# A change to a kernel

A Trainium2 kernel in raw Bass. Each change is traced through the code before it is run; then its result is given, and at the end why.

## The inputs

From the reference program:

~~~python
kernel_name = 'mk_flamingo_gated_d2_seqx_r4_8be546'
~~~

The reference program's inputs, by name, type and shape:

~~~text
x: float32 [4, 512, 256]
ctx_1024: float32 [4, 512, 256]
mask_BxS2_bf1: bool [4, 512]
g_xattn: float32 [2]
g_ffn: float32 [2]
L0_xattn_Wq: float32 [256, 256]
L0_xattn_bq: float32 [256]
L0_xattn_Wk: float32 [256, 256]
L0_xattn_bk: float32 [256]
L0_xattn_Wv: float32 [256, 256]
L0_xattn_bv: float32 [256]
L0_xattn_Wp: float32 [256, 256]
L0_xattn_bp: float32 [256]
L0_ffn_gate_w: float32 [8, 256]
L0_ffn_lb_bias: float32 [8]
L0_ffn_expert_gate_w: float32 [8, 128, 256]
L0_ffn_expert_up_w: float32 [8, 128, 256]
L0_ffn_expert_down_w: float32 [8, 256, 128]
L0_ffn_shared_gate_w: float32 [256, 256]
L0_ffn_shared_up_w: float32 [256, 256]
L0_ffn_shared_down_w: float32 [256, 256]
L1_xattn_w_sim: float32 [768]
L1_xattn_b_sim: float32 [1]
L1_xattn_W_qv: float32 [1024, 256]
L1_xattn_b_qv: float32 [256]
L1_ffn_w_gate: float32 [1024, 256]
L1_ffn_w_up: float32 [1024, 256]
L1_ffn_w_down: float32 [256, 1024]
~~~

## The kernel

This version passes the check below. Parts that the changes do not touch are left out, as marked.

~~~python
from contextlib import ExitStack
import concourse.bass as bass
from concourse import mybir
from concourse.alu_op_type import AluOpType as ALU
ACT = mybir.ActivationFunctionType
F32 = mybir.dt.float32
BF16 = mybir.dt.bfloat16
U8 = mybir.dt.uint8
U16 = mybir.dt.uint16
AX_X = mybir.AxisListType.X
ds = bass.ds
P = 128
B = 4
S = 512
D = 256
DC = D // P
QT = S // P
T = B * QT
H = 16
# ... lines 20 to 22 left out
STEPS = B * NG
E = 8
I = 128
# ... lines 26 to 29 left out
EPS = 1e-5
BIG = 1e30
HPAD = 32
XROWS = 32
# ... lines 34 to 38 left out
Q1, Q2, Q3 = slice(0, 3), slice(3, 5), slice(5, 6)
K1, K2, K3 = slice(1, 6, 2), slice(2, 5, 2), slice(0, 1)
# ... lines 41 to 64 left out
            v = v.rearrange("p (a b c) -> p a b c", a=shape[0], b=shape[1])
        views.append(v)
    return views
def row_statistics(nc, sb, sem, per, tag, halves=False):
    st, x_sb = per["st"], per["x"]
    tmp = sb("lntmp" + tag, [P, 4, T], F32)
    mean = sb("mean" + tag, [P, T], F32)
    rstd = sb("rstd" + tag, [P, T], F32)
    power = sb("power" + tag, [P, T], F32)
# ... lines 74 to 102 stand in the diff
            "power": ctx.enter_context(nc.sbuf_tensor("norm_power" + tag, [P, QT], F32))}
    for n in ("steps", "power_ready", "stats_done", "centred", "normed"):
        norm[n] = ctx.enter_context(nc.semaphore(n + tag))
    return norm
def normalise_batch(pool, per, norm, b):
    st, x_sb, tmp, steps = per["st"], per["x"], norm["tmp"], norm["steps"]
    own = slice(b * QT, (b + 1) * QT)
    ready = 5 * b
    if b == 0:
        pool.memset(norm["power"][:, :], -0.5).then_inc(norm["power_ready"], 1)
        pool.wait_ge(norm["power_ready"], 1)
    pool.wait_ge(norm["stats_done"], (b + 1) * QT)
    pool.tensor_tensor(tmp[:, 0, own], st[:, own, 1], st[:, own, 4], ALU.subtract)
    pool.tensor_tensor(tmp[:, 1, own], st[:, own, 1], st[:, own, 4], ALU.add)
    pool.tensor_tensor(tmp[:, 2, own], st[:, own, 2], st[:, own, 5], ALU.add).then_inc(steps, 1)
    pool.wait_ge(steps, ready + 1)
    pool.tensor_tensor(tmp[:, 3, own], tmp[:, 0, own], tmp[:, 0, own], ALU.mult)
    pool.tensor_scalar(tmp[:, 4, own], tmp[:, 1, own], -0.5, None, ALU.mult)
    pool.tensor_scalar(tmp[:, 5, own], tmp[:, 2, own], 1.0 / D, None, ALU.mult).then_inc(steps, 1)
    pool.wait_ge(steps, ready + 2)
    pool.tensor_scalar(tmp[:, 6, own], tmp[:, 3, own], 0.25, EPS, ALU.mult, ALU.add).then_inc(steps, 1)
    pool.wait_ge(steps, ready + 3)
    pool.tensor_tensor(tmp[:, 7, own], tmp[:, 5, own], tmp[:, 6, own], ALU.add).then_inc(steps, 1)
    pool.wait_ge(steps, ready + 4)
    pool.tensor_tensor(tmp[:, 8, own], tmp[:, 7, own], norm["power"][:, 0:QT], ALU.pow).then_inc(steps, 1)
    pool.wait_ge(steps, ready + 5)
    tiles = range(b * QT, (b + 1) * QT)
    for t in tiles:
        last = pool.tensor_scalar(norm["tile"](t), x_sb[:, t, :], 1.0, tmp[:, 4, t:t + 1], ALU.mult, ALU.add)
    last.then_inc(norm["centred"], 1)
    pool.wait_ge(norm["centred"], b + 1)
# ... lines 134 to 158 stand in the diff
    id16 = c16[:, B_ID:B_ID + P]
    cos = c32[:, C_COS:C_SIN].rearrange("p (q d) -> p q d", q=QT)
    sin = c32[:, C_SIN:C_TRI].rearrange("p (q d) -> p q d", q=QT)
    preset = c16[:, B_PRE:C16].rearrange("p (h r) -> p h r", r=XROWS)
    with ExitStack() as ctx:
        sb = lambda n, s, d: ctx.enter_context(nc.sbuf_tensor(n, s, d))
        ps = lambda n, s, d: ctx.enter_context(nc.psum_tensor(n, s, d))
        sem = lambda n: ctx.enter_context(nc.semaphore(n))
        wq, wk, wv = (sb(n, [P, DC, D], F32) for n in ("wq", "wk", "wv"))
        bqk = sb("bqk", [P, 2 * D], F32)
        bv = sb("bv", [P, D], F32)
# ... lines 170 to 172 left out
        qkb = sb("qkb", [P, 2, 2 * H, HD], F32)
        rope2 = sb("rope2", [P, 2 * H, HD], F32)
        qkr = sb("qkr", [P, 2, 2 * H, HD], F32)
        rest = sb("rest", [P, 2 * H, HD], F32)
        stack = sb("stack", [P, 2, 2 * H, P], BF16)
        mbias = sb("mbias", [P, T], F32)
        mean, rstd, rstd_ready, ln_vector, ln_pool = row_statistics(nc, sb, sem, per, "A", halves=True)
        ps_st = [ps(f"ps_st{i}", [P, 8, P], BF16) for i in range(4)]
# ... lines 181 to 186 stand in the diff
        vb_done, mask_done = sem("vb_done"), sem("mask_done")
        rope_half, rope_done, rest1_done = sem("rope_half"), sem("rope_done"), sem("rest1_done")
        part1_done, part2_done, part3_done = sem("part1_done"), sem("part2_done"), sem("part3_done")
        stackT_done, stackT_v, stackT_a = sem("stackT_done"), sem("stackT_v"), sem("stackT_a")
        block = ctx.enter_context(nc.Block())
        va_v = va[:, :, :].rearrange("p s (k j d) -> p s k j d", k=QT, j=G)
        parts = lambda u, first: stack[:, u, first:first + H, 0:96].rearrange("p h (s d) -> p h s d", d=HD)
        def stack_out(copy, dst, i, n):
            at = (n // QT) * H + 8 * (i % 2)
# ... lines 196 to 225 stand in the diff
                dve.tensor_copy(vm, m.broadcast_to([P, B, NG, G]))
            def normalise(n):
                wait(dve, xT_done, n)
                dve.tensor_scalar(xn[:, :], x_sb[:, ds(n, 1), :], mean[:, ds(n, 1)], rstd[:, ds(n, 1)],
                                  ALU.subtract, ALU.mult).then_inc(xn_ready, 1)
            def third_part(n, u):
                dve.wait_ge(part2_done, n + 1)
                for first, slot, src in ((0, Q3, Q2), (H, K3, K2)):
                    last = dve.tensor_tensor(parts(u, first)[:, :, slot.start, :], rest[:, first:first + H, :],
                                             parts(u, first)[:, :, src.start, :], ALU.subtract)
                dve.tensor_copy(stack[:, u, H:2 * H, 96 + MASK_ROW],
# ... lines 237 to 242 left out
            def projections(n, u):
                dve.wait_ge(proj_done, n + 1)
                wait(dve, rope_done, n - 1)
                dve.tensor_tensor(qkb[:, u, :, :], ps_qk[:, :].rearrange("p (h d) -> p h d", d=HD),
                                  bqk[:, :].rearrange("p (h d) -> p h d", d=HD), ALU.add).then_inc(qk_copied, 1)
                out = va_v[:, ds((n // QT) * NG, NG), ds(n % QT, 1), :, 0:HD].rearrange("p g k j d -> p (g k) j d")
                heads = lambda v: v[:, :].rearrange("p (g j d) -> p g j d", g=NG, j=G)
                dve.tensor_tensor(out, heads(ps_v), heads(bv), ALU.add).then_inc(vb_done, 1)
                dve.wait_ge(vb_done, n + 1)
                dve.tensor_scalar(out, out, per["mask"][:, ds(n, 1)], None, ALU.mult).then_inc(v_copied, 1)
# ... lines 253 to 255 left out
                dve.tensor_copy(xnT[:, u, :, :], ps_T[:, :, :]).then_inc(xT_copied, 1)
            def step(n, u):
                if live(n):
                    projections(n, u)
                if live(n + 1):
                    transposed(n + 1, 1 - u)
                if live(n + 2):
                    normalise(n + 2)
                if live(n - 3):
# ... lines 265 to 273 stand in the diff
            def first_part(n, u):
                act.wait_ge(rope_done, n + 1)
                wait(act, stackT_done, 4 * (n - 1))
                for first, slots in ((0, Q1), (H, K1)):
                    src = qkr[:, u, first:first + H, :].rearrange("p h (o d) -> p h o d", o=1)
                    last = act.copy(parts(u, first)[:, :, slots, :], src.broadcast_to([P, H, 3, HD]))
                last.then_inc(part1_done, 1)
            def second_part(n, u):
                act.wait_ge(rest1_done, n + 1)
                for first, slots in ((0, Q2), (H, K2)):
                    src = rest[:, first:first + H, :].rearrange("p h (o d) -> p h o d", o=1)
                    last = act.copy(parts(u, first)[:, :, slots, :], src.broadcast_to([P, H, 2, HD]))
                last.then_inc(part2_done, 1)
            def stack_copy(n):
                for i in (2, 3):
                    act.wait_ge(stackT_done, 4 * n + i + 1)
                    last = stack_out(act.copy, ks, i, n)
                last.then_inc(stackT_a, 1)
            def step(n, u):
                if live(n):
                    first_part(n, u)
                if live(n - 1):
# ... lines 296 to 305 stand in the diff
                wait(pool, rest1_done, n - 1)
                c = cos[:, ds(n % QT, 1), :].broadcast_to([P, 2 * H, HD])
                s = sin[:, ds(n % QT, 1), :]
                lo, hi = slice(0, HD // 2), slice(HD // 2, HD)
                pool.tensor_tensor(qkr[:, u, :, :], qkb[:, u, :, :], c, ALU.mult)
                pool.tensor_tensor(rope2[:, :, lo], qkb[:, u, :, hi], s[:, :, lo].broadcast_to([P, 2 * H, HD // 2]),
                                   ALU.mult)
                pool.tensor_tensor(rope2[:, :, hi], qkb[:, u, :, lo], s[:, :, hi].broadcast_to([P, 2 * H, HD // 2]),
                                   ALU.mult).then_inc(rope_half, 1)
                pool.wait_ge(rope_half, n + 1)
                pool.tensor_tensor(qkr[:, u, :, :], qkr[:, u, :, :], rope2[:, :, :], ALU.add).then_inc(rope_done, 1)
            def first_rest(n, u):
                pool.wait_ge(part1_done, n + 1)
                wait(pool, part3_done, n)
                for first, slot in ((0, Q1), (H, K1)):
                    last = pool.tensor_tensor(rest[:, first:first + H, :], qkr[:, u, first:first + H, :],
                                              parts(u, first)[:, :, slot.start, :], ALU.subtract)
                last.then_inc(rest1_done, 1)
            def step(n, u):
                if live(n):
                    rope(n, u)
                if live(n - 1):
                    first_rest(n - 1, 1 - u)
            schedule(pool, step)
        @block.tensor
        def _(pe):
            def stack_transposes(n, u):
                pe.wait_ge(part3_done, n + 1)
                for i in range(4):
# ... lines 335 to 338 left out
                    for h in range(8):
                        last = pe.transpose(ps_st[i][:, h, :], stack[:, u, 8 * i + h, :], id16)
# ... lines 341 to 343 left out
                wait(pe, xT_copied, n)
                for c in range(DC):
                    last = pe.transpose(ps_T[:, c, :], xn[:, c * P:(c + 1) * P], id32)
                last.then_inc(xT_done, 1)
            def projections(n, u):
                pe.wait_ge(xT_copied, n + 1)
                wait(pe, v_copied, n)
                pe.wait_ge(ctx_in[u], (n // 2 + 1) * 16)
                for out, src, w in ((ps_qk[:, 0:D], xnT, wq), (ps_qk[:, D:2 * D], ctxT, wk), (ps_v[:, :], ctxT, wv)):
# ... lines 353 to 359 stand in the diff
                if live(n):
# ... lines 361 to 367 stand in the diff
    with ExitStack() as ctx:
        sb = lambda n, s, d: ctx.enter_context(nc.sbuf_tensor(n, s, d))
        ps = lambda n, s, d: ctx.enter_context(nc.psum_tensor(n, s, d))
        sem = lambda n: ctx.enter_context(nc.semaphore(n))
        prob = sb("prob", [P, 2, G, S], F32)
        vst = sb("vst", [P, 2, QT, G * HPAD], F32)
        mx = sb("mx", [P, 2, QT, G], F32)
        minus = sb("minus", [P, QT, G], F32)
        mrest = sb("mrest", [P, 2, QT, G], F32)
# ... lines 377 to 390 left out
        block = ctx.enter_context(nc.Block())
        o32 = qs[:, :, :].rearrange("p h s -> p (h s)").bitcast(F32).rearrange("p (s c) -> p s c", s=STEPS)
        @block.sync
        def _(sp):
            sp.dma_start(bp[:, :], a["bp"].to_broadcast([P, D])).then_inc(bp_in, 16)
        @block.tensor
        def _(pe):
# ... lines 398 to 454 left out
        def _(dve):
            def maxima(f, u):
                wait(dve, split_done, f - 1)
                for idx in range(16):
                    dve.wait_ge(scored, f * 16 + idx + 1)
                    dve.tensor_reduce(mx[:, u, idx // G, idx % G:idx % G + 1], ps_f[idx % 2][:, :], AX_X,
                                      ALU.max).then_inc(max_done, 1)
            maxima(0, 0)
            maxima(1, 1)
            with dve.Fori(1, STEPS // 2) as half_f0:
                f0 = 2 * half_f0
                for u in range(2):
                    maxima(f0 + u, u)
        @block.gpsimd
        def _(pool):
# ... lines 470 to 475 left out
            def split(s, u):
# ... lines 477 to 481 left out
                pool.tensor_tensor(mrest[:, 0, :, :], mx[:, u, :, :], out[:, :, :, 0], ALU.add).then_inc(split1, 1)
# ... lines 483 to 485 left out
                pool.tensor_tensor(mrest[:, 1, :, :], mrest[:, 0, :, :], out[:, :, :, 1], ALU.add).then_inc(split1, 1)
# ... lines 487 to 493 left out
            def bias(t):
# ... lines 495 to 499 left out
                pool.tensor_tensor(xs, xs, gated[:, :], ALU.add).then_inc(gated_done, 1)
            pool.tensor_tensor(coef[:, :], per["mask"][:, :], per["gates"][:, 0:1].broadcast_to([P, T]), ALU.mult)\
# ... lines 502 to 515 left out
        def _(act):
# ... lines 517 to 545 left out
def phase_project(nc, a, per, norm, qs, loads):
    x_sb, st = per["x"], per["st"]
    id32 = per["c32"][:, C_ID:C_ID + P]
    o32 = qs[:, :, :].rearrange("p h s -> p (h s)").bitcast(F32).rearrange("p (s c) -> p s c", s=STEPS)
    with ExitStack() as ctx:
        sb = lambda n, s, d: ctx.enter_context(nc.sbuf_tensor(n, s, d))
        ps = lambda n, s, d: ctx.enter_context(nc.psum_tensor(n, s, d))
        sem = lambda n: ctx.enter_context(nc.semaphore(n))
# ... lines 554 to 556 left out
        on = sb("on", [P, QT, D], F32)
# ... lines 558 to 565 left out
        block = ctx.enter_context(nc.Block())
        @block.sync
        def _(sp):
            sp.dma_start(wp[:, :, :], a["wp"]).then_inc(wp_in, 16)
            for dst, src, arrived in loads:
                sp.dma_start(dst, src).then_inc(arrived, 16)
        @block.scalar
        def _(act):
            def stage_sums(s, u):
                wait(act, t_done, s - 1)
                act.copy(stage[:, u, :], o32[:, ds(s, 1), 0:S].rearrange("p o c -> p (o c)")).then_inc(staged, 1)
            def transposed(b):
                for i in range(2):
                    act.wait_ge(oT_done, b * 2 + i + 1)
                    last = act.copy(onT[:, :, i * 2 * P:(i + 1) * 2 * P], ps_o[i][:, :, :])
                last.then_inc(oT_ready, 1)
            for g in range(NG):
                stage_sums(g, g % 2)
            stage_sums(NG, 0)
            stage_sums(NG + 1, 1)
            transposed(0)
            with act.Fori(1, B - 1) as b:
                stage_sums(b * NG + 2, 0)
                stage_sums(b * NG + 3, 1)
                stage_sums(b * NG + 4, 0)
                stage_sums(b * NG + 5, 1)
                transposed(b)
            stage_sums(STEPS - 2, 0)
            stage_sums(STEPS - 1, 1)
            transposed(B - 1)
        @block.tensor
        def _(pe):
# ... lines 598 to 637 left out
        def _(pool):
            for b in range(B - 1):
                normalise_batch(pool, per, norm, b)
        @block.vector
        def _(dve):
# ... lines 643 to 652 left out
            def residual(b):
                for h in range(2):
                    k = b * 2 + h
                    dve.wait_ge(y_done, k + 1)
                    for q in range(2):
                        xs = x_sb[:, ds(b * QT + 2 * h + q, 1), :].rearrange("p o d -> p (o d)")
                        last = dve.scalar_tensor_tensor(out=xs, in0=ps_y[h][:, q, :],
                                                        scalar=coef[:, ds(b * QT + 2 * h + q, 1)],
                                                        in1=xs, op0=ALU.mult, op1=ALU.add)
                    last.then_inc(y_used, 1)
                    dve.wait_ge(y_used, k + 1)
                    for q in range(2):
                        dve.bn_stats(st[:, ds(b * QT + 2 * h + q, 1), :].rearrange("p o d -> p (o d)"),
                                     x_sb[:, ds(b * QT + 2 * h + q, 1), :].rearrange("p o d -> p (o d)"))\
# ... lines 667 to 674 left out
def phase_experts(nc, a, per, norm, xT_all, scratch, nselT, up, down, w32, wjunk, wabs, up_in, w32_in):
    x_sb, c32, c16 = per["x"], per["c32"], per["c16"]
    id32 = c32[:, C_ID:C_ID + P]
    id16 = c16[:, B_ID:B_ID + P]
    order = list(range(E, NX)) + list(range(E))
    with ExitStack() as ctx:
        sb = lambda n, s, d: ctx.enter_context(nc.sbuf_tensor(n, s, d))
        ps = lambda n, s, d: ctx.enter_context(nc.psum_tensor(n, s, d))
        sem = lambda n: ctx.enter_context(nc.semaphore(n))
# ... lines 684 to 717 left out
        block = ctx.enter_context(nc.Block())
        @block.sync
        def _(sp):
            sp.dma_start(lb[:, :], a["lb"].to_broadcast([P, E])).then_inc(small_in, 16)
            sp.dma_start(skip[:, :, :].bitcast(U16), a["skip"]).then_inc(skip_in, 16)
            sp.wait_ge(pads, 1)
            sp.dma_start(gw[:, :, 0:E], a["gate_w"]).then_inc(small_in, 16)
        @block.gpsimd
        def _(pool):
            pool.memset(gw[:, :, :], 0.0).then_inc(pads, 1)
            pool.memset(ones[:, :], 1.0).then_inc(pads, 1)
            normalise_batch(pool, per, norm, B - 1)
            pool.memset(nsel[:, :, E:P], 0.0).then_inc(pads, 1)
            pool.wait_ge(mean_ready, 1)
            pool.wait_ge(up_in, 16 * (NX + 1))
            for e in range(E):
                pool.tensor_scalar(down[:, e, :], down[:, e, :], most[:, 2, e:e + 1], None, ALU.mult)\
                    .then_inc(scaled, 1)
        @block.tensor
        def _(pe):
# ... lines 738 to 815 left out
        def _(act):
            for k in range(2 * B):
                act.wait_ge(xT_done, k + 1)
                act.copy(xT_all[:, :, k * 2 * P:(k + 1) * 2 * P], ps_T[k % 2]).then_inc(kept, 1)
            act.wait_ge(lg_copied, 1)
            act.activation(score[:, :, :], logits[:, :, :], ACT.Sigmoid).then_inc(score_done, 1)
            def silu(c, k):
                act.wait_ge(gu_done, c * NX + k + 1)
                act.activation(sg[:, k % 2, :], ps_g[k % 2][:, :], ACT.Silu).then_inc(silu_done, 1)
            with act.Fori(0, B - 1) as c:
                for k in range(NX):
                    silu(c, k)
            act.wait_ge(w32_in, 16 * 3)
            for k in range(NX):
                silu(B - 1, k)
                if 1 <= k <= 3:
                    wait(act, abs_done, k - 1)
                    act.activation(wjunk, w32[:, k - 1, :], ACT.Abs, accum_out=wabs[:, k - 1:k]).then_inc(abs_done, 1)
        @block.vector
        def _(dve):
# ... lines 836 to 840 left out
            def residual(c):
                dve.wait_ge(h_used, (c + 1) * NX)
                for i in range(2):
                    xs = x_sb[:, ds(c * QT + 2 * i, 2), :]
                    dve.scalar_tensor_tensor(out=xs, in0=ps_y[i][:, :, :], scalar=per["gates"][:, 2:3], in1=xs,
                                             op0=ALU.mult, op1=ALU.add).then_inc(y_used, 1)
                dve.wait_ge(y_used, 2 * c + 2)
                for i in range(QT):
                    dve.bn_stats(per["st"][:, ds(c * QT + i, 1), :].rearrange("p o d -> p (o d)"),
                                 x_sb[:, ds(c * QT + i, 1), :].rearrange("p o d -> p (o d)"))
# ... lines 851 to 855 left out
            dve.tensor_copy(tri[:, :, :], c32[:, C_TRI:C_TRI + E * E].rearrange("p (e f) -> p e f", f=E))
# ... lines 857 to 860 left out
            for b in range(B):
                last = dve.tensor_tensor(logits[:, b * QT:(b + 1) * QT, :], ps_lg[:, :, HPAD * b:HPAD * b + E],
                                         lb[:, :].rearrange("p (o e) -> p o e", o=1).broadcast_to([P, QT, E]), ALU.add)
# ... lines 864 to 866 left out
            own = score[:, :, :].rearrange("p t (e o) -> p t e o", o=1).broadcast_to([P, T, E, E])
            before = tri[:, :, :].rearrange("p (o e) f -> p o e f", o=1).broadcast_to([P, T, E, E])
            dve.tensor_tensor(beats[:, :, :, :], other, own, ALU.is_gt)
            link(dve.tensor_tensor(ties[:, :, :, :], other, own, ALU.is_equal))
            link(dve.tensor_tensor(ties[:, :, :, :], ties[:, :, :, :], before, ALU.mult))
            link(dve.tensor_tensor(beats[:, :, :, :], beats[:, :, :, :], ties[:, :, :, :], ALU.add))
            hidden(0, 0, True)
            link(dve.tensor_reduce(rank[:, :, :], beats[:, :, :, :], AX_X, ALU.add))
# ... lines 875 to 879 left out
            link(dve.tensor_reduce(total[:, 0, :], weight, AX_X, ALU.add))
            link(dve.tensor_scalar(total[:, 1, :], total[:, 0, :], 1e-8, None, ALU.add))
# ... lines 882 to 890 left out
            dve.tensor_reduce(sums[:, :, :], both[:, :, :, :], AX_X, ALU.add).then_inc(sums_ready, 1)
# ... lines 892 to 903 left out
def phase_coattend(nc, a, per, ffn, free, ctok, ctxT, wqv, w32, wabs, wq16, wstat, ctx_in):
    x_sb, c32 = per["x"], per["c32"]
    id32 = c32[:, C_ID:C_ID + P]
    with ExitStack() as ctx:
        sb = lambda n, s, d: ctx.enter_context(nc.sbuf_tensor(n, s, d))
        ps = lambda n, s, d: ctx.enter_context(nc.psum_tensor(n, s, d))
        sem = lambda n: ctx.enter_context(nc.semaphore(n))
# ... lines 911 to 923 left out
        own = sb("own", [P, QT], F32)
# ... lines 925 to 931 left out
        mean, rstd, rstd_ready, ln_vector, ln_pool = row_statistics(nc, sb, sem, per, "C")
# ... lines 933 to 949 left out
        block = ctx.enter_context(nc.Block())
        @block.sync
        def _(sp):
            sp.dma_start(wsim[:, :, :], a["wsim"]).then_inc(w_in, 16)
            sp.dma_start(w1[:, :], a["w1"].to_broadcast([P, D])).then_inc(w_in, 16)
            sp.dma_start(bsim[:, :], a["bsim"].to_broadcast([P, 1])).then_inc(w_in, 16)
            sp.dma_start(bqv[:, :], a["bqv"].to_broadcast([P, D])).then_inc(w_in, 16)
# ... lines 957 to 963 left out
        def _(pe):
# ... lines 965 to 1013 left out
            def features(b, v, q):
# ... lines 1015 to 1019 left out
                cols = slice(q * P, (q + 1) * P)
# ... lines 1021 to 1059 left out
        def _(dve):
            def normalise(b, v):
                for q in range(QT):
                    n = b * QT + q
                    dve.tensor_scalar(e[:, v, q, :], x_sb[:, ds(n, 1), :].rearrange("p o d -> p (o d)"),
                                      mean[:, ds(n, 1)], rstd[:, ds(n, 1)], ALU.subtract, ALU.mult)\
                       .then_inc(e_ready, 1)
            def transposed(b, v):
# ... lines 1068 to 1071 left out
                for c in range(DC):
                    last = dve.tensor_scalar(sT[:, c, :], eT[:, v, c, :], wsim[:, 1, c:c + 1],
                                             wsim[:, 0, c:c + 1], ALU.mult, ALU.add)
# ... lines 1075 to 1079 left out
            def own_part(b, v):
                for q in range(QT):
                    last = dve.tensor_tensor_reduce(out=junk[:, q, :], in0=e[:, v, q, :], in1=w1[:, :], scale=1.0,
                                                    scalar=0.0, op0=ALU.mult, op1=ALU.add,
                                                    accum_out=own[:, q:q + 1])
                last.then_inc(own_done, 1)
            def sim_maxima(b):
                dve.wait_ge(max_ready, (b + 1) * QT)
                dve.wait_ge(own_done, b + 1)
                dve.tensor_tensor(z[:, 0, :], own[:, :], nmax[:, :], ALU.subtract).then_inc(z_half, 1)
                dve.wait_ge(z_half, b + 1)
                dve.tensor_scalar(z[:, 1, :], z[:, 0, :], bsim[:, 0:1], None, ALU.add).then_inc(z_ready, 1)
# ... lines 1092 to 1104 left out
            def pooled_weights(b):
# ... lines 1106 to 1110 left out
                for c in range(DC):
                    last = dve.scalar_tensor_tensor(out=wx[:, c, :], in0=wqv[:, 3, c, :], scalar=hc[:, c:c + 1],
                                                    in1=wqv[:, 0, c, :], op0=ALU.mult, op1=ALU.add)
                last.then_inc(wx_ready, 1)
            def residual(b, q):
                n = b * QT + q
                dve.wait_ge(out_done, n + 1)
                dve.tensor_tensor(yb[:, q % 2, :], ps_T[q % 2][:, 0, :], bqv[:, :], ALU.add).then_inc(biased, 1)
                dve.wait_ge(biased, n + 1)
                xs = x_sb[:, ds(n, 1), :].rearrange("p o d -> p (o d)")
                dve.scalar_tensor_tensor(out=xs, in0=yb[:, q % 2, :], scalar=per["gates"][:, 1:2], in1=xs,
                                         op0=ALU.mult, op1=ALU.add).then_inc(out_used, 1)
                dve.wait_ge(out_used, n + 1)
                dve.bn_stats(per["st"][:, ds(n, 1), :].rearrange("p o d -> p (o d)"), xs)\
# ... lines 1125 to 1150 left out
            ln_vector(dve)
            dve.wait_ge(rstd_ready, 2)
# ... lines 1153 to 1164 left out
        def _(act):
            with act.Fori(0, B) as b:
                for q in range(QT):
                    n = b * QT + q
                    act.wait_ge(max_ready, n + 1)
                    act.activation(att[:, q, :], ps_S[q % 2][:, :], ACT.Exp, bias=nmax[:, q:q + 1],
                                   accum_out=lsum[:, q:q + 1]).then_inc(exp_done, 1)
                for q in range(QT):
                    n = b * QT + q
                    act.wait_ge(attT_done, n + 1)
                    if q > 1:
                        act.wait_ge(q_done, n - 1)
                    act.copy(attT[:, q % 2, :, :], ps_A[:, :, :]).then_inc(attT_ready, 1)
                act.wait_ge(nz_ready, b + 1)
                act.activation(ez[:, :], z[:, 1, :], ACT.Exp, bias=nz[:, 0:1], accum_out=ezs[:, 0:1])\
                   .then_inc(ez_ready, 1)
        @block.gpsimd
        def _(pool):
            pool.memset(ones[:, :], 1.0).then_inc(ones_ready, 1)
            ln_pool(pool)
            def quantise_weights(i):
                pool.tensor_scalar(w32[:, i, :], w32[:, i, :], wstat[:, 3 + i:4 + i], MAGIC, ALU.mult, ALU.add)\
                    .then_inc(quant, 1)
                pool.wait_ge(quant, 3 * i + 1)
                pool.tensor_scalar(w32[:, i, :], w32[:, i, :], MAGIC + 1.0, MAGIC - 1.0, ALU.min, ALU.max)\
                    .then_inc(quant, 1)
                pool.wait_ge(quant, 3 * i + 2)
                pool.tensor_scalar(wq16[:, i, :], w32[:, i, :], 1.0, -MAGIC, ALU.mult, ALU.add).then_inc(quant, 1)
            for b in range(B):
                pool.wait_ge(z_ready, b + 1)
                pool.partition_all_reduce(z[:, 2, :], z[:, 1, :], P, bass.bass_isa.ReduceOp.max)\
                    .then_inc(zmax_ready, 1)
                for q in range(QT):
                    pool.wait_ge(qT_ready, b * QT + q + 1)
                    cols = slice(q * P, (q + 1) * P)
                    pool.tensor_tensor(ehT[:, b % 2, :, cols], eT[:, b % 2, :, cols], hqT[:, b % 2, :, cols],
                                       ALU.mult).then_inc(eh_ready, 1)
                if b:
                    normalise_batch(pool, per, ffn, b - 1)
                if b == 0:
                    pool.wait_ge(wstat_step, 2)
                if b < 3:
                    quantise_weights(b)
def phase_bitffn(nc, per, ffn, xn, free, wq16, wstat, out):
    x_sb, c16 = per["x"], per["c16"]
    id16 = c16[:, B_ID:B_ID + P]
    wg, wu = (wq16[:, i, :].rearrange("p (c n) -> p c n", c=DC) for i in range(2))
    wd = wq16[:, 2, :].rearrange("p (c n) -> p c n", c=IC)
    with ExitStack() as ctx:
        sb = lambda n, s, d: ctx.enter_context(nc.sbuf_tensor(n, s, d))
        ps = lambda n, s, d: ctx.enter_context(nc.psum_tensor(n, s, d))
        sem = lambda n: ctx.enter_context(nc.semaphore(n))
# ... lines 1217 to 1237 left out
        block = ctx.enter_context(nc.Block())
        ABS, AMAX, INV, SX, AG, AU = range(6)
        @block.sync
        def _(sp):
            ov = out.rearrange("b (q p) d -> p (b q) d", p=P)
            with sp.Fori(0, T) as n:
                sp.wait_ge(y_used, n + 1)
                sp.dma_start(ov[:, ds(n, 1), :], x_sb[:, ds(n, 1), :]).then_inc(stored, 16)
            sp.wait_ge(stored, 16 * T)
        @block.gpsimd
        def _(pool):
            def quantise(n, u):
                if n % QT == 0:
                    pool.wait_ge(scales_ready, n // QT + 1)
                pool.tensor_scalar(xr[:, u, :], xn[:, n, :], amax[:, SX, n:n + 1], MAGIC, ALU.mult, ALU.add)\
                    .then_inc(xr_done, 1)
                pool.wait_ge(xr_done, n + 1)
                wait(pool, xT_done, n - 1)
                pool.tensor_scalar(xq[:, u, :], xr[:, u, :], 1.0, -MAGIC, ALU.mult, ALU.add).then_inc(xq_ready, 1)
            def rounded(n, u):
                pool.wait_ge(r_ready, n + 1)
                wait(pool, hT_done, n - 1)
                pool.tensor_scalar(hq[:, u, :], r[:, u, :], 1.0, -MAGIC, ALU.mult, ALU.add).then_inc(hq_ready, 1)
            quantise(0, 0)
            quantise(1, 1)
            normalise_batch(pool, per, ffn, B - 1)
            for n in range(T + 1):
                if n + 2 < T:
                    quantise(n + 2, n % 2)
                if n:
                    rounded(n - 1, 1 - n % 2)
        @block.vector
        def _(dve):
            def scales(b):
                own = slice(b * QT, (b + 1) * QT)
                dve.wait_ge(ffn["normed"], b + 1)
                dve.tensor_reduce(amax[:, ABS, own], xn[:, own, :], AX_X, ALU.max, apply_absolute_value=True)\
                   .then_inc(scale_step, 1)
                dve.wait_ge(scale_step, 3 * b + 1)
                dve.tensor_scalar(amax[:, AMAX, own], amax[:, ABS, own], 1e-5, None, ALU.max).then_inc(scale_step, 1)
                dve.wait_ge(scale_step, 3 * b + 2)
                dve.reciprocal(amax[:, INV, own], amax[:, AMAX, own])
                dve.tensor_scalar(amax[:, AG, own], amax[:, AMAX, own], wstat[:, 0:1], 1.0 / 127.0, ALU.mult, ALU.mult)
                dve.tensor_scalar(amax[:, AU, own], amax[:, AMAX, own], wstat[:, 1:2], 1.0 / 127.0, ALU.mult, ALU.mult)\
                   .then_inc(scale_step, 1)
                dve.wait_ge(scale_step, 3 * b + 3)
                dve.tensor_scalar(amax[:, SX, own], amax[:, INV, own], 127.0, None, ALU.mult).then_inc(scales_ready, 1)
# ... lines 1285 to 1305 left out
            def residual(n, u):
                dve.wait_ge(y_done, n + 1)
                xs = x_sb[:, ds(n, 1), :].rearrange("p o d -> p (o d)")
                dve.scalar_tensor_tensor(out=xs, in0=ps_y[u][:, :], scalar=ys[:, ds(n, 1)], in1=xs,
                                         op0=ALU.mult, op1=ALU.add).then_inc(y_used, 1)
# ... lines 1311 to 1319 left out
            dve.tensor_scalar(gd[:, 0:1], wstat[:, 2:3], per["gates"][:, 3:4], 1.0 / 127.0, ALU.mult, ALU.mult)
# ... lines 1321 to 1324 left out
        def _(act):
            def silu(n, u):
                act.wait_ge(gate_done, n + 1)
                wait(act, t_ready, n - 1)
                act.activation(sg[:, u, :], ps_g[:, :], ACT.Silu, scale=amax[:, AG, ds(n, 1)]).then_inc(silu_done, 1)
            def rounding(n, u):
                act.wait_ge(f_ready, n + 1)
                wait(act, hq_ready, n - 1)
                act.activation(r[:, u, :], t[:, u, :], ACT.Copy, scale=hs[:, u, 3:4], bias=MAGIC).then_inc(r_ready, 1)
            def transposed(n, u):
                act.wait_ge(hT_done, n + 1)
                wait(act, y_done, n - 1)
                act.copy(hqT[:, u, :, :], ps_h[:, :, :]).then_inc(hT_ready, 1)
            def step(n, u):
                if live(n):
                    silu(n, u)
                if live(n - 1):
                    rounding(n - 1, 1 - u)
                if live(n - 2):
                    transposed(n - 2, u)
            schedule(act, step)
        @block.tensor
        def _(pe):
# ... lines 1348 to 1353 left out
            def gate_up(n, u):
                pe.wait_ge(xT_ready, n + 1)
                for out_, w, used, done in ((ps_g, wg, silu_done, gate_done), (ps_u, wu, t_ready, up_done)):
                    wait(pe, used, n)
                    for half in range(2):
                        cols = slice(half * 512, half * 512 + 512)
# ... lines 1360 to 1385 left out
            schedule(pe, step)
def build(nc, a, out, stop=99):
    outer = ExitStack()
    with outer:
        sb = lambda n, s, d: outer.enter_context(nc.sbuf_tensor(n, s, d))
        per = {
            "x": sb("x", [P, T, D], F32), "st": sb("st", [P, T, 6], F32),
            "c32": sb("c32", [P, C32], F32), "c16": sb("c16", [P, C16], BF16),
            "mask_u8": sb("mask_u8", [P, T], U8), "mask": sb("mask", [P, T], F32),
# ... lines 1395 to 1401 stand in the diff
        with ExitStack() as inner:
            va = inner.enter_context(nc.sbuf_tensor("va", [P, STEPS, QT * G * (HD + 1)], F32))
            phase_prepare(nc, a, per, qs, ks, va)
            phase_attend(nc, a, per, qs, ks, va)
        wabs = sb("wabs", [P, 3], F32)
        late = ks[:, :, :].rearrange("p h s -> p (h s)").bitcast(F32)
        cuts = [0, T * D, 2 * T * D, 2 * T * D + 4 * DC * D, 2 * T * D + 4 * DC * D + 6 * INNER]
        ctok, ctxT, wqv, w32 = (late[:, lo:hi] for lo, hi in zip(cuts, cuts[1:]))
        ctok = ctok.rearrange("p (t d) -> p t d", d=D)
# ... lines 1411 to 1413 left out
        with ExitStack() as ctx:
            sbb = lambda n, s, d: ctx.enter_context(nc.sbuf_tensor(n, s, d))
# ... lines 1416 to 1422 left out
            loads += [(w32[:, i, :], a[n], arrived["weights"]) for i, n in enumerate(("wg", "wu", "wd"))]
            queries = qs[:, :, :].rearrange("p h s -> p (h s)").bitcast(F32)
            halves = queries.rearrange("p (s a d) -> p s a d", s=STEPS, d=D)
            moe = batch_norm_state(nc, ctx, "_moe", lambda t: halves[:, T // 2 + t // 2, 2 + t % 2, :])
            phase_project(nc, a, per, moe, qs, loads)
            if stop > 1:
# ... lines 1429 to 1431 left out
                phase_experts(nc, a, per, moe, xT_all, scratch, nselT, up, down, w32, wjunk, wabs, arrived["experts"],
                              arrived["weights"])
        if stop > 2:
            with ExitStack() as ctx:
                sbc = lambda n, s, d: ctx.enter_context(nc.sbuf_tensor(n, s, d))
# ... lines 1437 to 1444 left out
        if stop <= 3:
            with ExitStack() as ctx:
                st = ctx.enter_context(nc.semaphore("st"))
                block = ctx.enter_context(nc.Block())
                @block.sync
                def _(sp):
                    sp.dma_start(out.rearrange("b (q p) d -> p (b q) d", p=P), per["x"][:, :, :]).then_inc(st, 16)
                    sp.wait_ge(st, 16)
def constants():
    import numpy as np
    c32 = np.zeros((P, C32), np.float32)
    c32[:, C_ID:C_ID + P] = np.eye(P)
# ... lines 1457 to 1461 left out
    c32[:, C_COS:C_SIN] = cos.reshape(QT, P, HD).transpose(1, 0, 2).reshape(P, -1)
    c32[:, C_SIN:C_TRI] = sin.reshape(QT, P, HD).transpose(1, 0, 2).reshape(P, -1)
    c32[:, C_TRI:C_TRI + E * E] = np.tril(np.ones((E, E)), -1).reshape(1, -1)
    c16 = np.zeros((P, C16), np.float32)
    c16[:, B_ID:B_ID + P] = np.eye(P)
# ... lines 1467 to 1470 left out
    c16[:, B_PRE:C16] = pre.reshape(1, -1)
# ... lines 1472 to 1475 left out
    return c32, bits(c16), bits(skip)
def layout(inputs):
# ... lines 1478 to 1485 left out
    a["mask"] = np.ascontiguousarray(i["mask_BxS2_bf1"].reshape(T, P).T).view(np.uint8)
    a["gates"] = row(np.concatenate([i["g_xattn"], i["g_ffn"]]))
    a["wq"], a["wk"], a["wv"] = (chunks(i[f"L0_xattn_W{n}"].T) for n in "qkv")
    a["bqk"] = row(np.concatenate([i["L0_xattn_bq"], i["L0_xattn_bk"]]))
    a["bv"], a["bp"] = row(i["L0_xattn_bv"]), row(i["L0_xattn_bp"])
# ... lines 1491 to 1495 left out
    a["up"] = np.ascontiguousarray(np.stack([gate, up], 1).reshape(NX, 2, I, DC, P).transpose(0, 4, 1, 3, 2))
# ... lines 1497 to 1505 left out
    a["c32"], a["c16"], a["skip"] = constants()
# ... lines 1507 to 1520 left out
~~~

## The check

Each version is built for the chip and then run in the instruction-level simulator with its race detector on. The run must end, and the outputs must be finite and agree with the reference within bounds. A version can fail by a data race, a semaphore race, a deadlock, NaN or inf, wrong values, a read of memory that it has not written, or a refusal by the build. The simulator fills memory that was never written with NaN and refuses most reads of bytes that still belong to an earlier tile.

## Change 1, to the kernel above

~~~diff
--- before.py
+++ after.py
@@ -74,29 +74,33 @@
     chain = sem("ln_chain" + tag)
     var_ready = sem("var_ready" + tag)
     rstd_ready = sem("rstd_ready" + tag)
-    def vector(dve):
+    def vector(dve, i=0, tiles=(0, T)):
+        own = slice(*tiles)
+        steps = (4 if halves else 3) * i
         if halves:
-            for t in range(T):
+            for t in range(*tiles):
                 last = dve.bn_stats(st[:, t, :], x_sb[:, t, :])
             last.then_inc(chain, 1)
-            dve.wait_ge(chain, 1)
-        n = int(halves)
-        dve.tensor_tensor(tmp[:, 0, :], st[:, :, 1], st[:, :, 4], ALU.subtract)
-        dve.tensor_tensor(tmp[:, 1, :], st[:, :, 1], st[:, :, 4], ALU.add)
-        dve.tensor_tensor(tmp[:, 2, :], st[:, :, 2], st[:, :, 5], ALU.add).then_inc(chain, 1)
-        dve.wait_ge(chain, n + 1)
-        dve.tensor_tensor(tmp[:, 3, :], tmp[:, 0, :], tmp[:, 0, :], ALU.mult)
-        dve.tensor_scalar(mean[:, :], tmp[:, 1, :], 0.5, None, ALU.mult).then_inc(chain, 1)
-        dve.wait_ge(chain, n + 2)
-        dve.tensor_scalar(tmp[:, 0, :], tmp[:, 3, :], 0.25, EPS, ALU.mult, ALU.add).then_inc(chain, 1)
-        dve.wait_ge(chain, n + 3)
-        dve.scalar_tensor_tensor(out=tmp[:, 1, :], in0=tmp[:, 2, :], scalar=1.0 / D, in1=tmp[:, 0, :],
+            steps += 1
+            dve.wait_ge(chain, steps)
+        dve.tensor_tensor(tmp[:, 0, own], st[:, own, 1], st[:, own, 4], ALU.subtract)
+        dve.tensor_tensor(tmp[:, 1, own], st[:, own, 1], st[:, own, 4], ALU.add)
+        dve.tensor_tensor(tmp[:, 2, own], st[:, own, 2], st[:, own, 5], ALU.add).then_inc(chain, 1)
+        dve.wait_ge(chain, steps + 1)
+        dve.tensor_tensor(tmp[:, 3, own], tmp[:, 0, own], tmp[:, 0, own], ALU.mult)
+        dve.tensor_scalar(mean[:, own], tmp[:, 1, own], 0.5, None, ALU.mult).then_inc(chain, 1)
+        dve.wait_ge(chain, steps + 2)
+        dve.tensor_scalar(tmp[:, 0, own], tmp[:, 3, own], 0.25, EPS, ALU.mult, ALU.add).then_inc(chain, 1)
+        dve.wait_ge(chain, steps + 3)
+        dve.scalar_tensor_tensor(out=tmp[:, 1, own], in0=tmp[:, 2, own], scalar=1.0 / D, in1=tmp[:, 0, own],
                                  op0=ALU.mult, op1=ALU.add).then_inc(var_ready, 1)
-    def pool(pool_):
-        pool_.memset(power[:, :], -0.5).then_inc(rstd_ready, 1)
-        pool_.wait_ge(rstd_ready, 1)
-        pool_.wait_ge(var_ready, 1)
-        pool_.tensor_tensor(rstd[:, :], tmp[:, 1, :], power[:, :], ALU.pow).then_inc(rstd_ready, 1)
+    def pool(pool_, i=0, tiles=(0, T)):
+        own = slice(*tiles)
+        if i == 0:
+            pool_.memset(power[:, :], -0.5).then_inc(rstd_ready, 1)
+            pool_.wait_ge(rstd_ready, 1)
+        pool_.wait_ge(var_ready, i + 1)
+        pool_.tensor_tensor(rstd[:, own], tmp[:, 1, own], power[:, own], ALU.pow).then_inc(rstd_ready, 1)
     return mean, rstd, rstd_ready, vector, pool
 def batch_norm_state(nc, ctx, tag, tile):
     norm = {"tile": tile, "tmp": ctx.enter_context(nc.sbuf_tensor("norm_tmp" + tag, [P, 9, T], F32)),
@@ -134,25 +138,6 @@
     for t in tiles:
         last = pool.tensor_scalar(norm["tile"](t), norm["tile"](t), tmp[:, 8, t:t + 1], 0.0, ALU.mult, ALU.add)
     last.then_inc(norm["normed"], 1)
-def phase_load(nc, a, per):
-    with ExitStack() as ctx:
-        sem = lambda n: ctx.enter_context(nc.semaphore(n))
-        loaded, gates = sem("loaded"), sem("gates")
-        block = ctx.enter_context(nc.Block())
-        @block.sync
-        def _(sp):
-            xv = a["x"].rearrange("b (q p) d -> p (b q) d", p=P)
-            for b in range(B):
-                sp.dma_start(per["x"][:, 4 * b:4 * b + 4, :], xv[:, 4 * b:4 * b + 4, :]).then_inc(loaded, 16)
-            sp.wait_ge(loaded, 16 * (B + 3))
-        @block.scalar
-        def _(act):
-            act.dma_start(per["gates_raw"][:, :], a["gates"].to_broadcast([P, 4])).then_inc(gates, 16)
-            act.dma_start(per["c32"][:, :], a["c32"]).then_inc(loaded, 16)
-            act.dma_start(per["c16"][:, :].bitcast(U16), a["c16"]).then_inc(loaded, 16)
-            act.dma_start(per["mask_u8"][:, :], a["mask"]).then_inc(loaded, 16)
-            act.wait_ge(gates, 16)
-            act.activation(per["gates"][:, :], per["gates_raw"][:, :], ACT.Tanh)
 def phase_prepare(nc, a, per, qs, ks, va):
     x_sb, c32, c16 = per["x"], per["c32"], per["c16"]
     id32 = c32[:, C_ID:C_ID + P]
@@ -181,6 +166,8 @@
         ps_T = ps("ps_T", [P, DC, P], F32)
         ps_qk = ps("ps_qk", [P, 2 * D], F32)
         ps_v = ps("ps_v", [P, D], F32)
+        first_x_in, x_in, consts, masks, gates = (sem("first_x_in"), sem("x_in"), sem("consts"), sem("masks"),
+                                                  sem("gates_in"))
         weights, ctx_in = sem("weights"), [sem("ctx_in0"), sem("ctx_in1")]
         xn_ready, xT_done, xT_copied = sem("xn_ready"), sem("xT_done"), sem("xT_copied")
         proj_done, qk_copied, v_copied = sem("proj_done"), sem("qk_copied"), sem("v_copied")
@@ -196,30 +183,36 @@
             return copy(dst[:, ds(at, 8), ds((n % QT) * P, P)], ps_st[i][:, :, :])
         @block.sync
         def _(sp):
+            xv = a["x"].rearrange("b (q p) d -> p (b q) d", p=P)
+            def load_x(b):
+                sp.dma_start(x_sb[:, QT * b:QT * (b + 1), :], xv[:, QT * b:QT * (b + 1), :])\
+                  .then_inc(x_in if b else first_x_in, 16)
+            load_x(0)
             for w, n in ((wq, "wq"), (wk, "wk"), (wv, "wv")):
                 sp.dma_start(w[:, :, :], a[n]).then_inc(weights, 16)
-            sp.dma_start(bqk[:, :], a["bqk"].to_broadcast([P, 2 * D])).then_inc(weights, 16)
-            sp.dma_start(bv[:, :], a["bv"].to_broadcast([P, D])).then_inc(weights, 16)
             def load(n, u):
                 wait(sp, proj_done, n - 1)
                 sp.dma_start(ctxT[:, u, :, :], a["ctxT"][ds(n, 1), :, :, :]).then_inc(ctx_in[u], 16)
             load(0, 0)
             load(1, 1)
+            for b in range(1, B):
+                load_x(b)
             with sp.Fori(1, T // 2) as half_n0:
                 n0 = 2 * half_n0
                 for u in range(2):
                     load(n0 + u, u)
         @block.vector
         def _(dve):
-            for u in range(2):
-                dve.tensor_copy(stack[:, u, :, 96:128], preset)
+            dve.wait_ge(first_x_in, 16)
+            ln_vector(dve, 0, (0, QT))
+            dve.wait_ge(masks, 16)
             dve.tensor_copy(per["mask"][:, :], per["mask_u8"][:, :]).then_inc(mask_done, 1)
             dve.wait_ge(mask_done, 1)
             dve.tensor_scalar(mbias[:, :], per["mask"][:, :], BIG, -BIG, ALU.mult, ALU.add).then_inc(mask_done, 1)
-            ln_vector(dve)
-            dve.wait_ge(rstd_ready, 2)
             dve.wait_ge(mask_done, 2)
-            dve.wait_ge(weights, 16 * 5)
+            dve.wait_ge(consts, 16 * 2)
+            for u in range(2):
+                dve.tensor_copy(stack[:, u, :, 96:128], preset)
             for k in range(QT):
                 m = per["mask"][:, k:T:QT].rearrange("p (b g j) -> p b g j", g=1, j=1)
                 vm = va_v[:, :, k, :, HD].rearrange("p (b g) j -> p b g j", b=B)
@@ -265,9 +258,14 @@
                     stack_copy(n - 3)
                 if live(n - 2):
                     third_part(n - 2, u)
+            dve.wait_ge(rstd_ready, 2)
             normalise(0)
             transposed(0, 0)
             normalise(1)
+            dve.wait_ge(x_in, 16 * (B - 1))
+            ln_vector(dve, 1, (QT, T))
+            dve.wait_ge(rstd_ready, 3)
+            dve.wait_ge(weights, 16 * 5)
             schedule(dve, step)
         @block.scalar
         def _(act):
@@ -296,10 +294,20 @@
                     second_part(n - 1, 1 - u)
                 if live(n - 2):
                     stack_copy(n - 2)
+            act.dma_start(per["gates_raw"][:, :], a["gates"].to_broadcast([P, 4])).then_inc(gates, 16)
+            act.dma_start(c32[:, :], a["c32"]).then_inc(consts, 16)
+            act.dma_start(c16[:, :].bitcast(U16), a["c16"]).then_inc(consts, 16)
+            act.dma_start(per["mask_u8"][:, :], a["mask"]).then_inc(masks, 16)
+            act.dma_start(bqk[:, :], a["bqk"].to_broadcast([P, 2 * D])).then_inc(weights, 16)
+            act.dma_start(bv[:, :], a["bv"].to_broadcast([P, D])).then_inc(weights, 16)
+            act.wait_ge(gates, 16)
+            act.activation(per["gates"][:, :], per["gates_raw"][:, :], ACT.Tanh)
             schedule(act, step)
         @block.gpsimd
         def _(pool):
-            ln_pool(pool)
+            ln_pool(pool, 0, (0, QT))
+            ln_pool(pool, 1, (QT, T))
+            pool.wait_ge(consts, 16 * 2)
             def rope(n, u):
                 pool.wait_ge(qk_copied, n + 1)
                 wait(pool, rope_done, n)
@@ -353,7 +361,6 @@
                     for c in range(DC):
                         last = pe.matmul(out, src[:, u, c, :], w[:, c, :], start=(c == 0), stop=(c == DC - 1))
                 last.then_inc(proj_done, 1)
-            pe.wait_ge(weights, 16 * 5)
             def step(n, u):
                 if live(n + 1):
                     x_transposes(n + 1, 1 - u)
@@ -361,7 +368,9 @@
                     projections(n, u)
                 if live(n - 3):
                     stack_transposes(n - 3, 1 - u)
+            pe.wait_ge(consts, 16 * 2)
             x_transposes(0, 0)
+            pe.wait_ge(weights, 16 * 5)
             schedule(pe, step)
 def phase_attend(nc, a, per, qs, ks, va):
     id16 = per["c16"][:, B_ID:B_ID + P]
@@ -1395,7 +1404,6 @@
             "coef": sb("coef", [P, T], F32),
             "gates_raw": sb("gates_raw", [P, 4], F32), "gates": sb("gates", [P, 4], F32),
         }
-        phase_load(nc, a, per)
         qs = sb("qs", [P, B * H, S], BF16)
         ks = sb("ks", [P, B * H, S], BF16)
         arrived = {n: outer.enter_context(nc.semaphore("arrived_" + n)) for n in ("experts", "context", "weights")}
~~~

### Trace

1. Hunks in diff order.
- Hunk 1, `row_statistics`: `vector` and `pool` gain `i` and `tiles`. This touches `st`, `tmp`, `mean`, `rstd`, `power` and the semaphores `chain`, `var_ready`, `rstd_ready`.
- Hunk 2: `phase_load` is removed, with its DMAs of x, gates, c32, c16 and mask_u8, its Tanh, and its semaphores `loaded` and `gates`.
- Hunk 3: five semaphores are added: `first_x_in`, `x_in`, `consts`, `masks`, `gates_in`.
- Hunk 4: SP loads x in four pieces. On DVE the order of statistics, mask work and `preset` copies changes.
- Hunk 5: DVE waits `rstd_ready` 2, normalises tiles 0 and 1, then does statistics part 1.
- Hunk 6: ACT issues six DMAs and the Tanh. Pool runs two parts, then waits `consts`.
- Hunks 7 and 8: PE waits `consts` before `x_transposes(0, 0)` and `weights` after it.
- Hunk 9: the call to `phase_load` goes.

2. Do the `chain` counts fit both parts? With halves=True and i=0, `steps` = 0. The last `bn_stats` of tiles 0..3 gives chain 1, `steps` becomes 1, and the wait is 1. The third tensor_tensor gives 2 (wait 2), the mean gives 3 (wait 3), and tmp 0 gives 4 (wait 4). The final op raises `var_ready` to 1. With i=1, `steps` = 4: the last `bn_stats` gives 5, `steps` is 5, and the waits are 5, 6, 7, 8 against increments to 5, 6, 7, 8. Four increments per part match the factor 4.

3. Phase C has halves=False and calls `ln_vector(dve)` with the defaults: steps 0, waits 1, 2, 3, increments 1, 2, 3. The defaults of `ln_pool(pool)` keep the memset, then wait `var_ready` 1 and reach `rstd_ready` 2. The slice (0, T) covers everything, so that caller is as it was.

4. Can the wait for `rstd_ready` 2 be met by a wrong increment? Pool: memset gives 1, wait 1, wait `var_ready` 1, pow on columns 0:4 gives 2, wait `var_ready` 2, pow on 4:16 gives 3. DVE raises `var_ready` to 2 only inside `ln_vector(dve, 1, ...)`, which stands after its own `dve.wait_ge(rstd_ready, 2)`. The third increment therefore comes after that wait. The pool's wait for `var_ready` 1 is also over by then, since it precedes the pow that gave 2.

5. Do DVE and Pool overlap in `tmp`? Pool's pow 0 reads `tmp[:, 1, 0:4]`. Part 1 on DVE writes columns 4:16 of rows 0..3, which are other bytes, and comes after `rstd_ready` 2 anyway. `power` is written whole at i=0 and waited for at 1, and the pow of part 1 follows on the same queue. The Pool caveat about different cores concerns partitions written by another core; here a wait stands between memset and pow.

6. x arrival. SP sends tiles 0..3 with `first_x_in` += 16. `dve.wait_ge(first_x_in, 16)` stands before the `bn_stats` of 0..3, a full count from a single DMA. The three later loads share `x_in`, and the wait is 16 * 3 = 48, their total, so no partial mix of engines can satisfy it. This heeds the DMA page of the Trainium skill, which says only the full increment means landed data. `normalise(0)` and `normalise(1)` read tiles 0 and 1, inside the first piece. The first read of tile 4 or above is `bn_stats(4)`, after the 48. The DMA writes to tiles 4..15 share no bytes with earlier reads of 0..3.

7. Could normalise read statistics that do not exist? Tiles 0 and 1 need `mean` columns 0 and 1, whose increment made chain 3 and was waited for, and `rstd` 0:4, waited for by `rstd_ready` 2. Inside `schedule`, `normalise(n + 2)` starts at tile 2, reaches 4 at n = 2 and 15 at n = 13. All of these come after `dve.wait_ge(rstd_ready, 3)`.

8. Constants. Readers of c32 and c16 in this phase:
- DVE's `preset` copies follow `dve.wait_ge(consts, 16 * 2)`.
- PE's `id32` in `x_transposes(0, 0)` follows `pe.wait_ge(consts, 16 * 2)`, and `id16` is read later on the same queue.
- Pool's `cos` and `sin` in `rope` follow its own consts wait.
- The ACT functions printed read `qkr`, `rest` and `ps_st` only.
Two DMAs make 32, a full total.

9. Mask. `mask_u8` is read after `dve.wait_ge(masks, 16)`, from its one DMA. `mask_done` goes 1, wait 1, `mbias` 2, wait 2. The `vm` copies read `per["mask"]` after both. The `preset` copies now stand later but still before `schedule`. They write `stack[..., 96:128]`, while ACT's parts write 0:96, so the bytes are disjoint. The mask-row write by `third_part` comes far later on the strict FIFO of DVE, past many waits, and PE reads `stack` only after `part3_done`.

10. Weights. SP adds 3 × 16 and ACT adds 2 × 16 for bqk and bv, so 80. PE waits 80 before `schedule`, whose `projections(0, 0)` is the first matmul. `x_transposes(0, 0)`, now ahead of that wait, reads `xn` and `id32` but no weight. DVE reads bqk and bv in `projections`, after its own 80. The `ps_T` transposes touch nothing that the moved wait guarded.

11. Is there a cycle? SP: `load(1, 1)` calls `wait(sp, proj_done, 0)`. The helper is in omitted lines, but a count of zero is met at once, so `load_x(1..3)` goes out. ACT issues six DMAs and waits only for `gates`, which its own first DMA feeds. DVE reaches `rstd_ready` 2 with only DMA and Pool behind it. `transposed(0, 0)` needs `xT_done` 1, for which PE needs `consts` and `xn_ready` 1 from `normalise(0)`. `normalise(1)` needs `xT_done` 1, already there. DVE then waits x_in, runs part 1, waits 3, waits 80 and enters step 0. PE step 0 takes tile 1 with `xn_ready` 2 and `xT_copied` 1, then `projections(0)`. Middle trips depend on unchanged waits. The last SP trip, load 15, waits `proj_done` 14, which does depend on the moved x loads, but SP issues `load_x(1..3)` before its loop.

12. The removed block also carried the barrier before prepare. What relied on it? gates: the Tanh waits `gates` 16, its full count, and it has no increment of its own. Its printed readers (`coef` in attend, the residuals, `gd` in `phase_bitffn`) stand in later Blocks, the first one block boundary away; the old Tanh relied on a block's end in the same way. Every moved DMA has a full-count waiter in this Block: first_x_in and x_in on DVE, consts on three engines, masks on DVE, gates on ACT. Later phases therefore find them landed.

13. Names and rules. `x_sb`, `c32`, `c16` and `a` are in scope in `phase_prepare`; `ln_vector` and `ln_pool` come from `row_statistics`. HWDGE DMAs from ACT and SP carry no cast: c16 goes through `bitcast(U16)`, and mask_u8 stays a byte tensor as in the old call. No SBUF or PSUM is added, and five semaphores are a small growth. Part-wise slices step one row in dim 0 and start at partition 0, so no quadrant question arises.

14. Weighing. No fault was found among the printed lines. The riskiest new access is `bn_stats` and normalise on tiles 4..15, loaded in the background; it is closed by `dve.wait_ge(x_in, 16 * (B - 1))` together with `dve.wait_ge(rstd_ready, 3)`. Next is the early transpose with `id32`, closed by PE's consts wait. What remains uncertain is the omitted `wait` and `schedule` helpers. The forecast is a run that ends with the right values.

Verdict before the run: it passes the check (chance of passing: 92 in 100).

### Result

The version passed the check.

## Why change 1 passed

A near version failed with a semaphore race:

~~~text
SemaphoreRace: SP (I-58) increments semaphore 106:x_in from 16 to 32 and is not ordered after DVE (I-89)'s wait for it >= 16, which can be met by SP (I-52) (incremented it to 16) and also by this update: on hardware the wait may pass after either.
~~~

From that version to this one:

~~~diff
--- before.py
+++ after.py
@@ -167,5 +167,6 @@
         ps_qk = ps("ps_qk", [P, 2 * D], F32)
         ps_v = ps("ps_v", [P, D], F32)
-        x_in, consts, masks, gates = sem("x_in"), sem("consts"), sem("masks"), sem("gates_in")
+        first_x_in, x_in, consts, masks, gates = (sem("first_x_in"), sem("x_in"), sem("consts"), sem("masks"),
+                                                  sem("gates_in"))
         weights, ctx_in = sem("weights"), [sem("ctx_in0"), sem("ctx_in1")]
         xn_ready, xT_done, xT_copied = sem("xn_ready"), sem("xT_done"), sem("xT_copied")
@@ -185,5 +186,6 @@
             xv = a["x"].rearrange("b (q p) d -> p (b q) d", p=P)
             def load_x(b):
-                sp.dma_start(x_sb[:, QT * b:QT * (b + 1), :], xv[:, QT * b:QT * (b + 1), :]).then_inc(x_in, 16)
+                sp.dma_start(x_sb[:, QT * b:QT * (b + 1), :], xv[:, QT * b:QT * (b + 1), :])\
+                  .then_inc(x_in if b else first_x_in, 16)
             load_x(0)
             for w, n in ((wq, "wq"), (wk, "wk"), (wv, "wv")):
@@ -202,5 +204,5 @@
         @block.vector
         def _(dve):
-            dve.wait_ge(x_in, 16)
+            dve.wait_ge(first_x_in, 16)
             ln_vector(dve, 0, (0, QT))
             dve.wait_ge(masks, 16)
@@ -261,5 +263,5 @@
             transposed(0, 0)
             normalise(1)
-            dve.wait_ge(x_in, 16 * B)
+            dve.wait_ge(x_in, 16 * (B - 1))
             ln_vector(dve, 1, (QT, T))
             dve.wait_ge(rstd_ready, 3)
@@ -360,5 +362,4 @@
                         last = pe.matmul(out, src[:, u, c, :], w[:, c, :], start=(c == 0), stop=(c == DC - 1))
                 last.then_inc(proj_done, 1)
-            pe.wait_ge(weights, 16 * 5)
             def step(n, u):
                 if live(n + 1):
@@ -370,4 +371,5 @@
             pe.wait_ge(consts, 16 * 2)
             x_transposes(0, 0)
+            pe.wait_ge(weights, 16 * 5)
             schedule(pe, step)
 def phase_attend(nc, a, per, qs, ks, va):
~~~

The fragile place is the first use of x. DVE must start `bn_stats` on tiles 0 to 3 while SP is loading the other twelve tiles, with no barrier between.

In the near version all four x loads raised `x_in`, and DVE began with `dve.wait_ge(x_in, 16)`. The message names that wait (I-89) and two increments that can meet it: SP I-52, which took the semaphore to 16, and SP I-58, from 16 to 32. By the differing lines these are likely `load_x(0)` and `load_x(1)`.

The deciding rule is in the message, and the Trainium skill's DMA page gives the chip's reason: the SDMA engines of a DMA finish independently, so increments of a later DMA can fill the count while bytes of the earlier one are missing. Issue order on SP does not help.

In the passing version `.then_inc(x_in if b else first_x_in, 16)` gives the first load its own semaphore, and `dve.wait_ge(first_x_in, 16)` has one possible source. The other three loads share `x_in`, but the only wait is for `16 * (B - 1)` = 48, their whole sum, so no subset meets it. The old `phase_load` was safe likewise: its wait, `16 * (B + 3)` = 112, was the sum of all seven increments on `loaded`. The near version's behaviour on a chip was not run.

The trace in hindsight. The forecast was right. Step 6 decided it: `first_x_in` gets 16 from a single DMA, and the wait on `x_in` is 16 * 3 = 48, the total. The near version's message confirms that this was the line to look at. Step 14 ranks reads of tiles 4 to 15 as riskiest, though the run's evidence points to the wait for tiles 0 to 3.

Recounted: `chain` ends at 8, `rstd_ready` at 3, `consts` at 32, `weights` at 80.

Step 11 rested on the left-out `wait` helper, `schedule` and the head of `x_transposes`; the pass settles for the simulator that these give no deadlock.

To carry over. When loads are split so that compute starts after the first piece, check every wait on their semaphore: it must count every increment that is ordered neither after the wait nor after the increments that the wait counts, or the first piece needs a semaphore of its own.
